# A change to a kernel

A Trainium2 kernel in Tile for eight cores. Each change is traced through the code before it is run; then its result is given, and at the end why.

## The inputs

From the reference program:

~~~python
kernel_name = 'mk_xattn_ffn_d1_seqx_r4_c97a85'
~~~

The reference program's inputs, by name, type and shape, before any split over the cores:

~~~text
x: bfloat16 [8, 512, 256]
ctx_1024: bfloat16 [8, 512, 256]
L0_xattn_w_igate: bfloat16 [4, 768]
L0_xattn_b_igate: bfloat16 [4]
L0_xattn_w_fgate: bfloat16 [4, 768]
L0_xattn_b_fgate: bfloat16 [4]
L0_xattn_ln_weight: bfloat16 [256]
L0_ffn_w_gate: bfloat16 [768, 256]
L0_ffn_w_up: bfloat16 [768, 256]
L0_ffn_w_down: bfloat16 [256, 768]
~~~

## The kernel

This version passes the check below.

~~~python
import math
import ml_dtypes
import numpy as np
import concourse.bass as bass
from concourse import mybir
from concourse.libnrt import CoreAddress
from concourse.replica_groups import get_dma_mask_from_physical, logical_to_physical_core_id
ALL = ("core_a", "core_b", "hbm")
GROUPS = [list(range(8))]
NEG = -1.0e30
SLOT = [1, 2, 3, 5, 6, 7]
def input_shard_spec():
    return {
        "x": (ALL, None, None),
        "ctx_1024": (ALL, None, None),
        "L0_ffn_w_down": (ALL, None),
    }
def _consts():
    eye = np.eye(128, dtype=np.float32)
    tri = np.triu(np.ones((128, 128), np.float32))
    mean = np.zeros((128, 2, 4), np.float32)
    for k in range(2):
        for e in range(2):
            mean[e * 64:e * 64 + 64, k, 2 * k + e] = 1.0 / 64
    cb = np.concatenate([eye, np.where(tri > 0, 0.0, NEG), tri, np.ones((128, 128)), mean.reshape(128, 8)], axis=1)
    rows = np.zeros((2, 4, 1796), np.float32)
    for h in range(4):
        rows[:, h, h * 128:(h + 1) * 128] = 1.0
        rows[:, h, 512 + h * 128:512 + (h + 1) * 128] = -1.0
        o = 1024 + (h // 2) * 128 + (h % 2) * 64
        rows[:, h, o:o + 64] = 1.0
        rows[:, h, 256 + o:256 + o + 64] = -1.0
        rows[:, h, 1664 + h] = 1.0
    rows[:, :, 1536:1664] = -1.0
    rows[:, :, 1668:1796] = 1.0
    neg = np.zeros((8, 1), np.float32)
    neg[4:] = -1.0
    return (eye, cb.astype(ml_dtypes.bfloat16), rows.reshape(8, 1796).astype(ml_dtypes.bfloat16), neg)
def kernel(tc, ins, outs):
    nc = tc.nc
    dt = mybir.dt
    f32, bf, i16, u16 = dt.float32, dt.bfloat16, dt.int16, dt.uint16
    OP, AF, AX = mybir.AluOpType, mybir.ActivationFunctionType, mybir.AxisListType
    V, S, G, T = nc.vector, nc.scalar, nc.gpsimd, nc.tensor
    x, ctx = ins["x"], ins["ctx_1024"]
    out = outs[0]
    cf_np, cb_np, c8_np, ng_np = _consts()
    cf_d = nc.inline_tensor(cf_np, name="const_f32")
    cb_d = nc.inline_tensor(cb_np, name="const_bf16")
    c8_d = nc.inline_tensor(c8_np, name="const_rows")
    ng_d = nc.inline_tensor(ng_np, name="const_neg")
    pid = nc.sync.partition_id()
    with tc.sbuf_pool(name="sb", bufs=1) as sb, tc.psum_pool(name="ps", bufs=1) as ps, \
            tc.sbuf_pool(name="wk", bufs=2) as wk:
        def tile(shape, dtype, name, pool=sb, **kw):
            return pool.tile(shape, dtype, name=name, **kw)
        def psA(shape, dtype=f32, name="psa"):
            return ps.tile(shape, dtype, name=name, tag="A", bufs=1)
        def psB(shape, dtype=f32, name="psb"):
            return ps.tile(shape, dtype, name=name, tag="B", bufs=2)
        def psC(shape, dtype=f32, name="psc"):
            return ps.tile(shape, dtype, name=name, tag="C", bufs=1)
        def psY(shape, dtype=f32, name="psy"):
            return ps.tile(shape, dtype, name=name, tag="Y", bufs=2)
        def psH(shape, dtype=f32, name="psh"):
            return ps.tile(shape, dtype, name=name, tag="H", bufs=2)
        xb = tile([128, 4, 256], bf, "xb")
        cx = tile([128, 4, 256], bf, "cx")
        cfs = tile([128, 128], f32, "cfs")
        cbs = tile([128, cb_np.shape[1]], bf, "cbs")
        c8s = tile([8, c8_np.shape[1]], bf, "c8s")
        ngs = tile([8, 1], f32, "ngs")
        wif = tile([8, 768], bf, "wif")
        brow = tile([1, 8], bf, "brow")
        x_v = x[0].rearrange("(c p) d -> p c d", p=128)
        c_v = ctx[0].rearrange("(c p) d -> p c d", p=128)
        lnw = tile([128, 256], bf, "lnw")
        wgu = tile([128, 2, 256], bf, "wgu")
        wd = tile([32, 768], bf, "wd")
        row = (pid * 6 // 8) * 128
        nc.sync.dma_start(out=xb[:, 0:2], in_=x_v[:, 0:2])
        nc.scalar.dma_start(out=cx[:], in_=c_v)
        nc.gpsimd.dma_start(out=cbs[:], in_=cb_d[:])
        nc.sync.dma_start(out=xb[:, 2:4], in_=x_v[:, 2:4])
        nc.scalar.dma_start(out=wif[0:4, :], in_=ins["L0_xattn_w_igate"][:, :])
        nc.scalar.dma_start(out=wif[4:8, :], in_=ins["L0_xattn_w_fgate"][:, :])
        S.preload_act_table_set("natural_log_exp_and_others")
        nc.sync.dma_start(out=wgu[:, 0, :], in_=ins["L0_ffn_w_gate"][bass.ds(row, 128), :])
        nc.sync.dma_start(out=wgu[:, 1, :], in_=ins["L0_ffn_w_up"][bass.ds(row, 128), :])
        nc.sync.dma_start(out=wd[:], in_=ins["L0_ffn_w_down"][:, :])
        nc.gpsimd.dma_start(out=cfs[:], in_=cf_d[:])
        nc.sync.dma_start(out=brow[:, 0:4], in_=ins["L0_xattn_b_igate"][:].unsqueeze(0))
        nc.sync.dma_start(out=brow[:, 4:8], in_=ins["L0_xattn_b_fgate"][:].unsqueeze(0))
        nc.gpsimd.dma_start(out=c8s[:], in_=c8_d[:])
        nc.gpsimd.dma_start(out=ngs[:], in_=ng_d[:])
        nc.gpsimd.dma_start(out=lnw[:], in_=ins["L0_xattn_ln_weight"][:].unsqueeze(0).to_broadcast([128, 256]))
        idf = cfs[:]
        idb, maskb, trib, oneb = (cbs[:, i * 128:(i + 1) * 128] for i in range(4))
        mean8 = cbs[:, 512:520].rearrange("p (k h) -> p k h", k=2)
        selc = c8s[:, 0:512]
        negsel = c8s[:, 512:1024].rearrange("k (h m) -> k h m", h=4)
        selp = c8s[:, 1024:1280].rearrange("k (h m) -> k h m", h=2)
        negselp = c8s[:, 1280:1536].rearrange("k (h m) -> k h m", h=2)
        negone8 = c8s[:, 1536:1664]
        eye8 = c8s[:, 1664:1668]
        warm = tile([128, 512], bf, "warm")
        V.memset(warm[:], 0.0)
        def keep_warm(n, pool_):
            dm = pool_([128, 512], f32, "dm")
            for _ in range(n):
                T.matmul(dm[:], lhsT=warm[:, 0:128], rhs=warm[:], start=True, stop=True)
        big8 = tile([8, 128], f32, "big8")
        V.memset(big8[:], -3.0e38)
        kTz = tile([128, 4, 512], bf, "kTz")
        V.memset(kTz[64:128, 0:4:2, :], 0.0)
        V.memset(kTz[0:64, 1:4:2, :], 0.0)
        sbd = tile([128, 3, 2, 2, 129], bf, "sbd")
        G.memset(sbd[:], 0.0)
        va = tile([128, 4, 4, 129], bf, "va")
        V.memset(va[:, :, :, 128:129], 1.0)
        cc = tile([128, 4], f32, "cc")
        V.memset(cc[:, 0:1], 1e-5)
        V.memset(cc[:, 3:4], 32768.0)
        V.memset(cc[:, 1:2], math.log(8.0))
        V.memset(cc[:, 2:3], math.log(math.sqrt(64e-5) * 8e-6))
        kps = [psC([128, 512], bf, "kps0"), psY([128, 512], bf, "kps1")]
        kT = tile([128, 2, 512], bf, "kT")
        wps = psA([128, 6, 8], bf, "wps")
        wT = tile([128, 6, 8], bf, "wT")
        st = tile([128, 4, 6], f32, "st")
        mv = tile([128, 4, 2], f32, "mv")
        xc = tile([128, 4, 256], bf, "xc")
        xps = [psH([128, 512], bf, f"xps{k}") for k in range(2)]
        xT = tile([128, 2, 512], bf, "xT")
        lnv = tile([128, 4], f32, "lnv")
        rstd = tile([128, 4], f32, "rstd")
        eb = tile([128, 4], f32, "eb")
        gp = psY([128, 3, 4, 8], f32, "gp")
        z = tile([128, 4, 8], f32, "z")
        na = tile([128, 4, 4], f32, "na")
        lf = tile([128, 4, 4], f32, "lf")
        lfs = tile([128, 2, 4, 4], bf, "lfs")
        ac = tile([128, 4, 2, 4], f32, "ac")
        asp = tile([128, 4, 2, 4], bf, "asp")
        pc = tile([128, 4, 4], f32, "pc")
        m = tile([8, 512], f32, "m")
        mh = tile([8, 512], bf, "mh")
        m8 = tile([8, 512], bf, "m8")
        a8 = tile([8, 512], bf, "a8")
        en = tile([128, 4, 4], f32, "en")
        lnh = tile([128, 4], f32, "lnh")
        w1 = tile([128, 256], f32, "w1")
        vm = tile([128, 4, 4], f32, "vm")
        rm = tile([8, 3, 4], bf, "rm")
        mr = m8[:, 127:511:128]
        wl = tile([128, 6, 4], f32, "wl")
        kw = tile([128, 6, 4, 64], bf, "kw")
        rt = tile([128, 2, 384], bf, "rt")
        qs = tile([128, 2, 384], bf, "qs")
        qkb = tile([128, 4, 4, 128], bf, "qkb")
        x1 = tile([128, 4, 256], f32, "x1")
        hm = tile([128, 4], f32, "hm")
        sh = tile([128, 704], bf, "sh")
        wall = tile([128, 8, 704], bf, "wall")
        def cs_(c):
            return slice(c * 128, (c + 1) * 128)
        class Quant:
            def __init__(self, w, nb, parts, nm):
                self.nb, self.parts, self.wv = nb, parts, w.rearrange("p (b e) -> p b e", e=32)
                self.am = tile([parts, nb], f32, "am" + nm)
                self.sc = tile([parts, nb], f32, "sc" + nm)
                self.iv = tile([parts, nb], f32, "iv" + nm)
                self.qi = tile([parts, nb, 32], i16, "qi" + nm)
                self.qb = tile([parts, nb, 32], bf, "qb" + nm)
                self.dq = tile([parts, nb, 32], bf, "dq" + nm)
            def bc(self, t):
                return t[:].unsqueeze(2).to_broadcast([self.parts, self.nb, 32])
            def amax(self):
                V.tensor_reduce(self.am[:], self.wv, AX.X, OP.max, apply_absolute_value=True)
            def scale(self):
                V.tensor_scalar(self.sc[:], self.am[:], 1.0 / 7.0, 1e-12, OP.mult, OP.max)
            def recip(self):
                V.reciprocal(self.iv[:], self.sc[:])
            def quant(self):
                V.tensor_tensor(self.qi[:], self.wv, self.bc(self.iv), OP.mult)
            def clip(self):
                V.tensor_scalar(self.qb[:], self.qi[:], -8.0, 7.0, OP.max, OP.min)
            def dequant(self):
                G.tensor_tensor(self.dq[:], self.qb[:], self.bc(self.sc), OP.mult)
            def flat(self):
                return self.dq[:].rearrange("p b e -> p (b e)")
        qg = Quant(wgu[:].rearrange("p a b -> p (a b)"), 16, 128, "g")
        qd = Quant(wd[:], 24, 32, "d")
        def w_transpose():
            gps = psC([128, 4, 128], bf, "gps")
            for a in range(4):
                T.transpose(gps[:, a, :], qg.flat()[:, a * 128:(a + 1) * 128], idb)
            S.copy(sh[:, 0:512], gps[:].rearrange("p a b -> p (a b)"))
            dps = psC([128, 6, 32], bf, "dps")
            for a in range(6):
                T.transpose(dps[:, a, :], qd.flat()[:, a * 128:(a + 1) * 128], idb[0:32, 0:32])
            S.copy(sh[:, 512:704], dps[:].rearrange("p a b -> p (a b)"))
        def w_gather():
            with tc.collective(replica_groups=GROUPS, shared_outs=[wall[:]], sems=1) as col:
                inc = col.remote_dma_broadcast_einops(wall[:], sh[:], remote_sem=col.sems[0], repeat="R p c -> S p R c")
                col.wait_inc(col.sems[0], inc, acquire=[wall[:]])
        def gm_local(parts, nm):
            loc = tile([128, 1], f32, "loc" + nm)
            V.tensor_reduce(loc[:], parts, AX.X, OP.max)
            tp = psA([128, 128], f32, "tp" + nm)
            T.matmul(tp[:], lhsT=loc[:].to_broadcast([128, 128]), rhs=idf, start=True, stop=True)
            return tp
        def gm_send(tp, nm):
            l1 = tile([128, 1], f32, "l1" + nm)
            V.tensor_reduce(l1[:], tp[:], AX.X, OP.max)
            ev = tile([128, 8], f32, "ev" + nm)
            with tc.collective(replica_groups=GROUPS, shared_outs=[ev[:]], sems=1) as col:
                inc = col.remote_dma_broadcast_einops(ev[:], l1[:], remote_sem=col.sems[0], repeat="R p c -> S p (R c)")
                col.wait_inc(col.sems[0], inc, acquire=[ev[:]])
            return ev
        def gm_scale(ev, nm, floor):
            jk = tile([128, 8], f32, "jk" + nm)
            s_ = tile([128, 1], f32, "scl" + nm)
            V.tensor_scalar(jk[:], ev[:], 1.0 / 32767.0, floor, OP.mult, OP.max, accum_out=s_[:])
            i_ = tile([128, 1], f32, "inv" + nm)
            V.reciprocal(i_[:], s_[:])
            return s_, i_
        gf = tile([128, 6, 512], f32, "gf")
        uf = tile([128, 6, 512], f32, "uf")
        gm = tile([128, 6], f32, "gm")
        um = tile([128, 6], f32, "um")
        hsg = tile([128, 1], f32, "hsg")
        gq = tile([128, 6, 512], i16, "gq")
        th = tile([128, 6, 512], f32, "th")
        sq = tile([128, 6, 512], u16, "sq")
        pf = tile([128, 6, 512], f32, "pf")
        uq = tile([128, 6, 512], i16, "uq")
        uqa = tile([128, 6, 512], i16, "uqa")
        pm = tile([128, 6], f32, "pm")
        f1 = tile([128, 1], f32, "f1")
        e1 = tile([128, 1], f32, "e1")
        pq = tile([128, 6, 512], i16, "pq")
        pqa = tile([128, 6, 512], i16, "pqa")
        om = tile([128, 6], f32, "om")
        f2 = tile([128, 1], f32, "f2")
        e2 = tile([128, 1], f32, "e2")
        so = tile([128, 1], f32, "so")
        oi = gq
        oq = tile([128, 6, 512], bf, "oq")
        ob = [tile([128, 256], bf, f"ob{c}") for c in range(4)]
        every = [tile([128, 8, 256], bf, f"every{c}") for c in range(4)]
        ring = [psB, psB, psC, psY, psY, psH]
        ring2 = [psB, psB, psC, psY]
        pts = {}
        def mm(mat, ic):
            pts[mat, ic] = pt = ring[ic]([128, 512], f32, f"gu{mat}{ic}")
            for k in range(2):
                T.matmul(pt[:], lhsT=wall[:, SLOT[ic], (mat * 2 + k) * 128:(mat * 2 + k + 1) * 128], rhs=xq[:, k, :],
                         start=(k == 0), stop=(k == 1))
            S.copy((gf, uf)[mat][:, ic, :], pt[:])
        def mx(mat, ic):
            V.tensor_reduce((gm, um)[mat][:, ic:ic + 1], pts[mat, ic][:], AX.X, OP.max, apply_absolute_value=True)
        def f_gq(ic):
            if ic == 0:
                S.activation(gq[:, ic, :], gf[:, ic, :], AF.Copy, scale=igv[:])
            else:
                G.tensor_scalar(gq[:, ic, :], gf[:, ic, :], igv[:], 1.0, OP.mult, OP.mult)
        def f_th(ic):
            S.activation(th[:, ic, :], gq[:, ic, :], AF.Tanh, scale=hsg[:])
        def f_sq(ic):
            if ic == 5:
                S.activation(sq[:, ic, :], th[:, ic, :], AF.Identity, scale=32768.0, bias=cc[:, 3:4])
            else:
                (V if ic == 0 else G).tensor_scalar(sq[:, ic, :], th[:, ic, :], 32768.0, 32768.0, OP.mult, OP.add)
        def f_pf(ic):
            V.tensor_tensor(pf[:, ic, :], gq[:, ic, :], sq[:, ic, :], OP.mult)
        def f_pm(ic):
            V.tensor_reduce(pm[:, ic:ic + 1], pf[:, ic, :], AX.X, OP.max, apply_absolute_value=True)
        def f_uqa(ic):
            S.activation(uqa[:, ic, :], uf[:, ic, :], AF.Abs, scale=iuv[:])
        def f_uq(ic):
            V.tensor_scalar(uq[:, ic, :], uf[:, ic, :], iuv[:], None, OP.mult)
        ENG = {mybir.EngineType.PE, mybir.EngineType.DVE, mybir.EngineType.Activation, mybir.EngineType.Pool}
        with tc.manual_schedule(engines=ENG):
            keep_warm(7, psB)
            for k in range(2):
                for c in range(4):
                    T.transpose(kps[k][:, cs_(c)], cx[:, c, k * 128:(k + 1) * 128], idb)
                S.copy(kT[:, k, :], kps[k][:])
                for e in range(2):
                    r = slice(e * 64, e * 64 + 64)
                    G.tensor_copy(kTz[r, 2 * k + e, :], kT[r, k, :])
            def ln_c(c):
                V.tensor_scalar(xc[:, c, :], xb[:, c, :], mv[:, c, 0:1], None, OP.subtract)
                for k in range(2):
                    T.transpose(xps[k][:, cs_(c)], xc[:, c, k * 128:(k + 1) * 128], idb)
            V.bn_stats(out=st[:, 0, :], in_=xb[:, 0, :])
            V.bn_stats(out=st[:, 1, :], in_=xb[:, 1, :])
            V.bn_aggr(out=mv[:, 0, :], in_=st[:, 0, :])
            V.bn_stats(out=st[:, 2, :], in_=xb[:, 2, :])
            V.bn_aggr(out=mv[:, 1, :], in_=st[:, 1, :])
            ln_c(0)
            V.bn_stats(out=st[:, 3, :], in_=xb[:, 3, :])
            ln_c(1)
            V.bn_aggr(out=mv[:, 2, :], in_=st[:, 2, :])
            V.bn_aggr(out=mv[:, 3, :], in_=st[:, 3, :])
            ln_c(2)
            ln_c(3)
            for k in range(6):
                T.transpose(wps[:, k, :], wif[:, k * 128:(k + 1) * 128], idb[0:8, 0:8])
            S.activation(lnv[:], mv[:, :, 1], AF.Ln, bias=cc[:, 0:1])
            V.tensor_copy(xT[:, 0, :], xps[0][:])
            S.copy(xT[:, 1, :], xps[1][:])
            V.tensor_copy(wT[:], wps[:])
            qg.amax()
            S.activation(rstd[:], lnv[:], AF.Exp, scale=-0.5)
            S.activation(eb[:], lnv[:], AF.Exp, scale=0.5, bias=cc[:, 2:3])
            keep_warm(2, psB)
            for c in range(4):
                T.matmul(gp[:, 0, c, :], lhsT=oneb[0:1, :], rhs=brow[:], start=(c == 0), stop=False)
                for k in range(4):
                    T.matmul(gp[:, 0, c, :], lhsT=kT[:, k % 2, cs_(c)], rhs=wT[:, 2 + k, :], start=False, stop=False)
            for c in range(4):
                for k in range(2):
                    T.matmul(gp[:, 1, c, :], lhsT=xT[:, k, cs_(c)], rhs=wT[:, k, :], start=False, stop=False)
            for c in range(4):
                for k in range(2):
                    T.matmul(gp[:, 2, c, 0:4], lhsT=kT[:, k, cs_(c)], rhs=mean8[:, k, :], start=False,
                             stop=(c == 3 and k == 1))
            V.tensor_scalar(lnh[:], lnv[:], -0.5, None, OP.mult)
            qg.scale()
            V.tensor_tensor(z[:], gp[:, 1], rstd[:].unsqueeze(2).to_broadcast([128, 4, 8]), OP.mult)
            qg.recip()
            V.tensor_tensor(z[:], gp[:, 0], z[:], OP.add)
            V.scalar_tensor_tensor(na[:], z[:, :, 4:8], -1.0, z[:, :, 4:8], OP.mult, OP.min)
            S.activation(na[:], na[:], AF.Exp)
            S.activation(na[:], na[:], AF.Ln, bias=1.0)
            V.tensor_copy(vm[:], gp[:, 2, :, 0:4])
            qg.quant()
            V.scalar_tensor_tensor(lfs[:, 0], z[:, :, 4:8], 0.0, na[:], OP.min, OP.subtract)
            V.scalar_tensor_tensor(lf[:], z[:, :, 4:8], 0.0, na[:], OP.min, OP.subtract)
            V.tensor_tensor(lfs[:, 1], lf[:], lfs[:, 0], OP.subtract)
            def scores(c, pool_):
                qk = pool_([128, 4, 128], f32, "qk")
                for h in range(4):
                    T.matmul(qk[:, h, :], lhsT=kTz[:, h, cs_(c)], rhs=xT[:, h // 2, cs_(c)], start=(h == 0), stop=(h == 3))
                S.copy(qkb[:, c], qk[:])
            lgs = {}
            def lg_mask(c):
                lgs[c] = psB([128, 4, 128], f32, "lg")
                T.matmul(lgs[c][:], lhsT=idb, rhs=maskb.unsqueeze(1).to_broadcast([128, 4, 128]), start=True, stop=False)
            def lg_a(c):
                T.matmul(lgs[c][:].rearrange("p h s -> p (h s)"), lhsT=a8[:, cs_(c)], rhs=selc, start=False, stop=False)
            def lg_m(c):
                for h in range(4):
                    T.matmul(lgs[c][:, h, :], lhsT=negsel[:, h, :], rhs=m8[:, cs_(c)], start=False, stop=(h == 3))
            scores(0, psH)
            scores(1, psC)
            scores(2, psH)
            pp = psY([128, 4, 4], f32, "pp")
            for part in range(2):
                T.matmul(pp[:], lhsT=trib, rhs=lfs[:, part], start=(part == 0), stop=False)
                for c in range(3):
                    T.matmul(pp[:, c + 1:4, :], lhsT=oneb,
                             rhs=lfs[:, part, c:c + 1, :].to_broadcast([128, 3 - c, 4]), start=False,
                             stop=(part == 1 and c == 2))
            lg_mask(0)
            lg_mask(1)
            qg.clip()
            qd.amax()
            V.tensor_tensor(ac[:], z[:, :, 0:4].unsqueeze(2).to_broadcast([128, 4, 2, 4]),
                            pp[:].unsqueeze(2).to_broadcast([128, 4, 2, 4]), OP.subtract)
            arp = psA([8, 512], f32, "arp")
            aps = psY([8, 512], bf, "aps")
            for c in range(4):
                T.transpose(arp[:, cs_(c)], ac[:, c].rearrange("p a h -> p (a h)"), idf)
            V.tensor_copy(asp[:, :, 0, :], ac[:, :, 0, :])
            V.tensor_tensor(asp[:, :, 1, :], ac[:, :, 0, :], asp[:, :, 0, :], OP.subtract)
            for c in range(4):
                T.transpose(aps[:, cs_(c)], asp[:, c].rearrange("p a h -> p (a h)"), idb)
            qd.scale()
            qd.recip()
            def scan(c):
                V.tensor_tensor_scan(m[:, cs_(c)], arp[:, cs_(c)], big8[:], m[:, c * 128 - 1:c * 128] if c else -3.0e38,
                                     OP.max, OP.max)
                S.copy(mh[:, cs_(c)], m[:, cs_(c)])
            def split(c):
                V.scalar_tensor_tensor(m8[:, cs_(c)], mh[:, cs_(c)], ngs[:], m[:, cs_(c)], OP.mult, OP.add)
            scan(0)
            S.copy(a8[:], aps[:])
            scan(1)
            split(0)
            scan(2)
            split(1)
            scan(3)
            split(2)
            S.copy(pc[:], pp[:])
            lg_a(0)
            lg_a(1)
            lg_m(0)
            lg_m(1)
            split(3)
            mc = psY([128, 4, 4], f32, "mc")
            def values(c):
                G.tensor_tensor(va[:, c, :, 0:64], cx[:, c, :].rearrange("p (h d) -> p h d", h=4),
                                vm[:, c, :].unsqueeze(2).to_broadcast([128, 4, 64]), OP.subtract)
                G.tensor_tensor(va[:, c, :, 64:128], va[:, c, :, 0:64], w1[:].rearrange("p (h d) -> p h d", h=4), OP.mult)
            G.tensor_scalar(w1[:], lnw[:], 1.0, 1.0, OP.mult, OP.add)
            values(0)
            values(1)
            qg.dequant()
            values(2)
            values(3)
            exs, cts, ys, sns, nns, vss, m2s, hxs = ({} for _ in range(8))
            hT = []
            def st_ex(c):
                exs[c] = tile([128, 4, 128], bf, f"ex{c}")
                S.activation(exs[c][:], lgs[c][:], AF.Exp)
            def st_ct(c):
                cts[c] = tile([128, 4, 128], bf, f"ct{c}")
                V.tensor_tensor(cts[c][:], exs[c][:], qkb[:, c], OP.mult)
            def st_y(c):
                ys[c] = y = psY([128, 4, 128], f32, "y")
                sns[c] = sn = psA([128, 4], f32, "sn")
                if c:
                    for p in range(2):
                        qc = qs[:, p, (c - 1) * 128:c * 128]
                        T.matmul(y[:, 2 * p:2 * p + 2, :], lhsT=qc, rhs=sbd[:, c - 1, p, :, 0:128], start=(p == 0), stop=False)
                        T.matmul(sn[:, 2 * p:2 * p + 2], lhsT=qc, rhs=sbd[:, c - 1, p, :, 128], start=(p == 0), stop=False)
                for h in range(4):
                    T.matmul(y[:, h, :], lhsT=cts[c][:, h, :], rhs=va[:, c, h, 0:128], start=(c == 0 and h == 0), stop=(h == 3))
                    T.matmul(sn[:, h:h + 1], lhsT=cts[c][:, h, :], rhs=va[:, c, h, 128:129], start=(c == 0 and h == 0), stop=(h == 3))
            def st_n(c):
                ysq = tile([128, 4, 64], f32, "ysq", wk)
                nn = tile([128, 4], f32, "nn", wk)
                vss[c] = vs = tile([128, 4], f32, "vs", wk)
                S.activation(ysq[:], ys[c][:, :, 0:64], AF.Square)
                V.scalar_tensor_tensor(nn[:], sns[c][:], -1.0, en[:, c, :], OP.mult, OP.max)
                V.tensor_tensor(nn[:], sns[c][:], nn[:], OP.max)
                S.activation(nn[:], nn[:], AF.Square, scale=math.sqrt(64e-5), bias=eb[:, c:c + 1])
                V.tensor_reduce(vs[:], ysq[:], AX.X, OP.add)
                V.tensor_tensor(vs[:], vs[:], nn[:], OP.add)
                S.activation(vs[:], vs[:], AF.Ln, scale=1.0 / 64)
                S.activation(vs[:], vs[:], AF.Exp, scale=-0.5)
            def st_x1(c):
                if c < 3:
                    yw = tile([128, 4, 64], f32, "yw", wk)
                    V.tensor_tensor(yw[:], ys[c][:, :, 64:128], vss[c][:].unsqueeze(2).to_broadcast([128, 4, 64]), OP.mult)
                    G.tensor_tensor(x1[:, c, :], yw[:].rearrange("p h d -> p (h d)"), xb[:, c, :], OP.add)
                    return
                for h in range(4):
                    hs = slice(h * 64, (h + 1) * 64)
                    V.scalar_tensor_tensor(x1[:, c, hs], ys[c][:, h, 64:128], vss[c][:, h:h + 1], xb[:, c, hs], OP.mult, OP.add)
            def st_bn(c):
                s2 = tile([128, 6], f32, "s2", wk)
                m2 = tile([128, 2], f32, "m2", wk)
                r2 = tile([128, 1], f32, "r2", wk)
                m2s[c] = (m2, r2)
                V.bn_stats(out=s2[:], in_=x1[:, c, :])
                V.bn_aggr(out=m2[:], in_=s2[:])
                S.activation(r2[:], m2[:, 1:2], AF.Ln, bias=cc[:, 0:1])
                S.activation(r2[:], r2[:], AF.Exp, scale=-0.5)
            def st_hx(c):
                m2, r2 = m2s[c]
                hxs[c] = hx = tile([128, 256], f32, "hx", wk)
                if not hT:
                    hT.extend(psH([128, 512], f32, f"hT{k}") for k in range(2))
                if c < 3:
                    nmr = tile([128, 1], f32, "nmr", wk)
                    G.tensor_scalar(nmr[:], m2[:, 0:1], r2[:], -1.0, OP.mult, OP.mult)
                    G.tensor_scalar(hx[:], x1[:, c, :], r2[:], nmr[:], OP.mult, OP.add)
                else:
                    V.tensor_scalar(hx[:], x1[:, c, :], m2[:, 0:1], r2[:], OP.subtract, OP.mult)
            def st_hm(c):
                V.tensor_reduce(hm[:, c:c + 1], hxs[c][:], AX.X, OP.max, apply_absolute_value=True)
            def st_hT(c):
                for k in range(2):
                    T.transpose(hT[k][:, cs_(c)], hxs[c][:, k * 128:(k + 1) * 128], idf)
            def st_kw(i, engs):
                o = i * (i - 1) // 2
                for j in range(i):
                    engs[j].tensor_tensor(kw[:, o + j, :, :], cx[:, j, :].rearrange("p (h d) -> p h d", h=4),
                                          wl[:, o + j, :].unsqueeze(2).to_broadcast([128, 4, 64]), OP.mult)
            def st_state(i):
                o = i * (i - 1) // 2
                for p in range(2):
                    sp = psC([128, 2, 129], f32, "sp")
                    for j in range(i):
                        T.matmul(sp[:], lhsT=kw[:, o + j, 2 * p:2 * p + 2, :].rearrange("p h d -> p (h d)"),
                                 rhs=va[:, j, 2 * p:2 * p + 2, :], start=(j == 0), stop=(j == i - 1))
                    S.copy(sbd[0:64, i - 1, p, 0, :], sp[0:64, 0, :])
                    S.copy(sbd[64:128, i - 1, p, 1, :], sp[64:128, 1, :])
            st_ex(0)
            V.tensor_tensor(rm[:], mr.unsqueeze(2).to_broadcast([8, 3, 4]),
                            eye8.unsqueeze(1).to_broadcast([8, 3, 4]), OP.mult)
            st_ex(1)
            st_ct(0)
            for c in range(4):
                T.matmul(mc[:, c, :], lhsT=m8[:, cs_(c)], rhs=eye8, start=(c == 0), stop=(c == 3))
            rb = psA([128, 3, 4], f32, "rb")
            T.matmul(rb[:], lhsT=negone8, rhs=rm[:].rearrange("k i h -> k (i h)"), start=True, stop=True)
            for i in range(1, 4):
                o = i * (i - 1) // 2
                V.tensor_tensor(wl[:, o:o + i, :], ac[:, 0:i, 0, :], rb[:, i - 1:i, :].to_broadcast([128, i, 4]), OP.add)
            V.tensor_tensor(en[:], pc[:], mc[:], OP.add)
            V.tensor_tensor(en[:], en[:], lnh[:].unsqueeze(2).to_broadcast([128, 4, 4]), OP.add)
            S.activation(wl[:], wl[:], AF.Exp)
            S.activation(en[:], en[:], AF.Exp, scale=-1.0, bias=cc[:, 1:2])
            st_y(0)
            rps = []
            for p in range(2):
                rp = psH([128, 384], f32, "rtp")
                T.matmul(rp[:], lhsT=negselp[:, p, :], rhs=m8[:, 128:512], start=True, stop=False)
                T.matmul(rp[:].rearrange("p (i s) -> p i s", i=3), lhsT=selp[:, p, :],
                         rhs=mr.unsqueeze(2).to_broadcast([8, 3, 128]), start=False, stop=True)
                rps.append(rp)
            st_ct(1)
            st_kw(1, [V])
            qd.quant()
            qd.clip()
            qd.dequant()
            st_n(0)
            S.activation(rt[:, 0, :], rps[0][:], AF.Exp)
            S.activation(rt[:, 1, :], rps[1][:], AF.Exp)
            st_state(1)
            lg_mask(2)
            lg_a(2)
            lg_m(2)
            st_ex(2)
            w_transpose()
            w_gather()
            V.tensor_tensor(qs[:], xT[:, :, 128:512], rt[:], OP.mult)
            scores(3, psC)
            st_kw(2, [V, G])
            st_y(1)
            lg_mask(3)
            lg_a(3)
            lg_m(3)
            st_x1(0)
            st_ct(2)
            st_n(1)
            st_ex(3)
            st_state(2)
            st_kw(3, [V, G, G])
            st_y(2)
            st_bn(0)
            st_x1(1)
            st_n(2)
            st_state(3)
            st_ct(3)
            st_hx(0)
            st_y(3)
            st_bn(1)
            st_x1(2)
            st_n(3)
            st_hx(1)
            st_hT(0)
            st_hm(0)
            st_x1(3)
            st_bn(2)
            st_hx(2)
            st_hT(1)
            st_bn(3)
            st_hm(1)
            st_hx(3)
            st_hT(2)
            st_hT(3)
            st_hm(2)
            st_hm(3)
            S.preload_act_table_set("exp_and_others")
            sx, ix = gm_scale(gm_send(gm_local(hm[:], "x"), "x"), "x", 1e-12)
            xi = tile([128, 2, 512], i16, "xi")
            xq = tile([128, 2, 512], bf, "xq")
            S.activation(xi[:, 0, :], hT[0][:], AF.Copy, scale=ix[:])
            V.tensor_scalar(xi[:, 1, :], hT[1][:], ix[:], None, OP.mult)
            for k in range(2):
                V.tensor_scalar(xq[:, k, :], xi[:, k, :], sx[:], None, OP.mult)
            for ic in range(6):
                mm(0, ic)
                mx(0, ic)
            for ic in range(5):
                mm(1, ic)
            tpg = gm_local(gm[:], "g")
            mx(1, 0)
            evg = gm_send(tpg, "g")
            mm(1, 5)
            mx(1, 1)
            mx(1, 2)
            sg, igv = gm_scale(evg, "g", 1e-12)
            V.tensor_scalar(hsg[:], sg[:], 0.5, None, OP.mult)
            f_gq(0)
            f_gq(1)
            f_gq(2)
            f_th(0)
            f_th(1)
            mx(1, 3)
            mx(1, 4)
            mx(1, 5)
            tpu = gm_local(um[:], "u")
            f_sq(0)
            f_pf(0)
            evu = gm_send(tpu, "u")
            f_sq(1)
            f_gq(3)
            f_th(2)
            f_pm(0)
            f_sq(2)
            f_gq(4)
            f_th(3)
            f_pf(1)
            f_pm(1)
            su, iuv = gm_scale(evu, "u", 1e-12)
            f_sq(3)
            f_gq(5)
            f_th(4)
            f_pf(2)
            f_pm(2)
            f_uqa(0)
            f_sq(4)
            f_th(5)
            f_pf(3)
            f_pm(3)
            f_sq(5)
            f_uqa(1)
            f_pf(4)
            f_pm(4)
            f_uqa(2)
            f_uqa(3)
            f_pf(5)
            f_pm(5)
            f_uqa(4)
            f_uqa(5)
            tpp = gm_local(pm[:], "p")
            V.tensor_scalar(f1[:], sg[:], 1.0 / 65536.0, None, OP.mult)
            V.tensor_scalar(e1[:], sg[:], 1e12 / 65536.0, None, OP.mult)
            V.reciprocal(e1[:], e1[:])
            evp = gm_send(tpp, "p")
            for ic in range(6):
                f_uq(ic)
            sp_, cp = gm_scale(evp, "p", e1[:])
            for ic in range(6):
                S.activation(pqa[:, ic, :], pf[:, ic, :], AF.Abs, scale=cp[:])
                G.tensor_scalar(pq[:, ic, :], pf[:, ic, :], cp[:], 1.0, OP.mult, OP.mult)
                jo = tile([128, 512], bf, "jo", wk)
                V.tensor_tensor_reduce(jo[:], pqa[:, ic, :], uqa[:, ic, :], 1.0, 0.0, OP.mult, OP.max, om[:, ic:ic + 1])
            tpo = gm_local(om[:], "o")
            V.scalar_tensor_tensor(f2[:], sp_[:], f1[:], su[:], OP.mult, OP.mult)
            V.tensor_scalar(e2[:], f2[:], 1e12, None, OP.mult)
            V.reciprocal(e2[:], e2[:])
            evo = gm_send(tpo, "o")
            for c in range(2):
                cs = cs_(c)
                V.tensor_tensor(gf[:, :, cs], pq[:, :, cs], uq[:, :, cs], OP.mult)
            s_o, co = gm_scale(evo, "o", e2[:])
            def quant_o(c):
                cs = cs_(c)
                if c < 2:
                    V.tensor_scalar(oi[:, :, cs], gf[:, :, cs], co[:], None, OP.mult)
                else:
                    V.scalar_tensor_tensor(oi[:, :, cs], pq[:, :, cs], co[:], uq[:, :, cs], OP.mult, OP.mult)
                S.copy(oq[:, :, cs], oi[:, :, cs])
            def down(c):
                pts[c] = pt = ring2[c]([128, 256], f32, f"dn{c}")
                for ic in range(6):
                    T.matmul(pt[:], lhsT=oq[:, ic, cs_(c)], rhs=wall[:, :, 512 + ic * 32:512 + (ic + 1) * 32],
                             start=(ic == 0), stop=(ic == 5))
            def final(c):
                V.scalar_tensor_tensor(ob[c][:], pts[c][:], so[:], x1[:, c, :], OP.mult, OP.add)
            quant_o(0)
            V.tensor_tensor(so[:], s_o[:], f2[:], OP.mult)
            quant_o(1)
            down(0)
            quant_o(2)
            final(0)
            down(1)
            quant_o(3)
            final(1)
            down(2)
            final(2)
            down(3)
            final(3)
        with tc.collective(replica_groups=GROUPS, shared_outs=[e[:] for e in every], sems=4) as col:
            for arm in tc.SwitchCoreId([mybir.EngineType.Pool], n=128):
                rank = arm.logical % 8
                base = arm.logical - rank
                root = logical_to_physical_core_id(base, 0)
                if rank:
                    peer = CoreAddress.from_physical(root)
                    mask = get_dma_mask_from_physical(logical_to_physical_core_id(arm.logical, 0), root)
                    for c in range(4):
                        col.remote_dma(every[c][:, rank], ob[c][:], remote_sem=col.sems[c], pid=peer.pnc,
                                       routing_id=peer.rid, dma_engine_mask=mask)
                else:
                    tot = sum(bin(get_dma_mask_from_physical(logical_to_physical_core_id(base + r, 0), root)).count("1")
                              for r in range(1, 8))
                    col.wait_entry_barrier(synchronizes=[e[:] for e in every])
                    for c in range(4):
                        col.wait_inc(col.sems[c], tot, acquire=[every[c][:]])
        out_v = out.rearrange("r (c p) d -> c p r d", p=128)
        with tc.If(pid == 0):
            for c in range(4):
                nc.sync.dma_start(out=out_v[c, :, 0, :], in_=ob[c][:])
            for c in range(4):
                nc.sync.dma_start(out=out_v[c, :, 1:8, :], in_=every[c][:, 1:8, :])
~~~

## The check

Each version is built for the chip and then run in the instruction-level simulator with its race detector on. The run must end, and the outputs must be finite and agree with the reference within bounds. A version can fail by a data race, a semaphore race, a deadlock, NaN or inf, wrong values, a read of memory that it has not written, or a refusal by the build. The simulator fills memory that was never written with NaN and refuses most reads of bytes that still belong to an earlier tile. Tile gives a tile its slot at its first write; tiles of one tag take their slots in the order in which the code first writes them, while other ready work may be reordered; a deadlock over slots is found when the kernel is built.

## Change 1, to the kernel above

~~~diff
--- before.py
+++ after.py
@@ -51,7 +51,7 @@
     ng_d = nc.inline_tensor(ng_np, name="const_neg")
     pid = nc.sync.partition_id()
     with tc.sbuf_pool(name="sb", bufs=1) as sb, tc.psum_pool(name="ps", bufs=1) as ps, \
-            tc.sbuf_pool(name="wk", bufs=2) as wk:
+            tc.sbuf_pool(name="wk", bufs=2) as wkp:
         def tile(shape, dtype, name, pool=sb, **kw):
             return pool.tile(shape, dtype, name=name, **kw)
         def psA(shape, dtype=f32, name="psa"):
@@ -71,7 +71,8 @@
         c8s = tile([8, c8_np.shape[1]], bf, "c8s")
         ngs = tile([8, 1], f32, "ngs")
         wif = tile([8, 768], bf, "wif")
-        brow = tile([1, 8], bf, "brow")
+        brow = tile([1, 12], bf, "brow")
+        V.memset(brow[:, 8:12], 0.0)
         x_v = x[0].rearrange("(c p) d -> p c d", p=128)
         c_v = ctx[0].rearrange("(c p) d -> p c d", p=128)
         lnw = tile([128, 256], bf, "lnw")
@@ -79,12 +80,13 @@
         wd = tile([32, 768], bf, "wd")
         row = (pid * 6 // 8) * 128
         nc.sync.dma_start(out=xb[:, 0:2], in_=x_v[:, 0:2])
+        nc.gpsimd.dma_start(out=cbs[:, 0:128], in_=cb_d[:, 0:128])
+        nc.scalar.dma_start(out=wif[0:4, :], in_=ins["L0_xattn_w_igate"][:, :])
+        nc.sync.dma_start(out=xb[:, 2:4], in_=x_v[:, 2:4])
         nc.scalar.dma_start(out=cx[:], in_=c_v)
-        nc.gpsimd.dma_start(out=cbs[:], in_=cb_d[:])
-        nc.sync.dma_start(out=xb[:, 2:4], in_=x_v[:, 2:4])
-        nc.scalar.dma_start(out=wif[0:4, :], in_=ins["L0_xattn_w_igate"][:, :])
         nc.scalar.dma_start(out=wif[4:8, :], in_=ins["L0_xattn_w_fgate"][:, :])
         S.preload_act_table_set("natural_log_exp_and_others")
+        nc.gpsimd.dma_start(out=cbs[:, 128:], in_=cb_d[:, 128:])
         nc.sync.dma_start(out=wgu[:, 0, :], in_=ins["L0_ffn_w_gate"][bass.ds(row, 128), :])
         nc.sync.dma_start(out=wgu[:, 1, :], in_=ins["L0_ffn_w_up"][bass.ds(row, 128), :])
         nc.sync.dma_start(out=wd[:], in_=ins["L0_ffn_w_down"][:, :])
@@ -135,7 +137,8 @@
         lnv = tile([128, 4], f32, "lnv")
         rstd = tile([128, 4], f32, "rstd")
         eb = tile([128, 4], f32, "eb")
-        gp = psY([128, 3, 4, 8], f32, "gp")
+        gp = psY([128, 2, 4, 12], f32, "gp")
+        wk = tile([128, 2, 12], bf, "wk")
         z = tile([128, 4, 8], f32, "z")
         na = tile([128, 4, 4], f32, "na")
         lf = tile([128, 4, 4], f32, "lf")
@@ -312,30 +315,31 @@
             V.tensor_copy(xT[:, 0, :], xps[0][:])
             S.copy(xT[:, 1, :], xps[1][:])
             V.tensor_copy(wT[:], wps[:])
+            V.tensor_copy(wk[:, :, 0:8], wT[:, 2:4, :])
+            V.tensor_copy(wk[:, :, 8:12], mean8)
             qg.amax()
+            qd.amax()
             S.activation(rstd[:], lnv[:], AF.Exp, scale=-0.5)
             S.activation(eb[:], lnv[:], AF.Exp, scale=0.5, bias=cc[:, 2:3])
-            keep_warm(2, psB)
-            for c in range(4):
-                T.matmul(gp[:, 0, c, :], lhsT=oneb[0:1, :], rhs=brow[:], start=(c == 0), stop=False)
-                for k in range(4):
-                    T.matmul(gp[:, 0, c, :], lhsT=kT[:, k % 2, cs_(c)], rhs=wT[:, 2 + k, :], start=False, stop=False)
+            T.matmul(gp[:, 0], lhsT=oneb[0:1, :], rhs=brow[:].unsqueeze(1).to_broadcast([1, 4, 12]),
+                     start=True, stop=False)
             for c in range(4):
                 for k in range(2):
-                    T.matmul(gp[:, 1, c, :], lhsT=xT[:, k, cs_(c)], rhs=wT[:, k, :], start=False, stop=False)
+                    T.matmul(gp[:, 0, c, :], lhsT=kT[:, k, cs_(c)], rhs=wk[:, k, :], start=False, stop=False)
+                    T.matmul(gp[:, 0, c, 0:8], lhsT=kT[:, k, cs_(c)], rhs=wT[:, 4 + k, :], start=False, stop=False)
             for c in range(4):
                 for k in range(2):
-                    T.matmul(gp[:, 2, c, 0:4], lhsT=kT[:, k, cs_(c)], rhs=mean8[:, k, :], start=False,
+                    T.matmul(gp[:, 1, c, 0:8], lhsT=xT[:, k, cs_(c)], rhs=wT[:, k, :], start=False,
                              stop=(c == 3 and k == 1))
             V.tensor_scalar(lnh[:], lnv[:], -0.5, None, OP.mult)
             qg.scale()
-            V.tensor_tensor(z[:], gp[:, 1], rstd[:].unsqueeze(2).to_broadcast([128, 4, 8]), OP.mult)
+            V.tensor_tensor(z[:], gp[:, 1, :, 0:8], rstd[:].unsqueeze(2).to_broadcast([128, 4, 8]), OP.mult)
             qg.recip()
-            V.tensor_tensor(z[:], gp[:, 0], z[:], OP.add)
+            V.tensor_tensor(z[:], gp[:, 0, :, 0:8], z[:], OP.add)
             V.scalar_tensor_tensor(na[:], z[:, :, 4:8], -1.0, z[:, :, 4:8], OP.mult, OP.min)
             S.activation(na[:], na[:], AF.Exp)
             S.activation(na[:], na[:], AF.Ln, bias=1.0)
-            V.tensor_copy(vm[:], gp[:, 2, :, 0:4])
+            V.tensor_copy(vm[:], gp[:, 0, :, 8:12])
             qg.quant()
             V.scalar_tensor_tensor(lfs[:, 0], z[:, :, 4:8], 0.0, na[:], OP.min, OP.subtract)
             V.scalar_tensor_tensor(lf[:], z[:, :, 4:8], 0.0, na[:], OP.min, OP.subtract)
@@ -355,6 +359,7 @@
                 for h in range(4):
                     T.matmul(lgs[c][:, h, :], lhsT=negsel[:, h, :], rhs=m8[:, cs_(c)], start=False, stop=(h == 3))
             scores(0, psH)
+            scores(3, psA)
             scores(1, psC)
             scores(2, psH)
             pp = psY([128, 4, 4], f32, "pp")
@@ -367,7 +372,6 @@
             lg_mask(0)
             lg_mask(1)
             qg.clip()
-            qd.amax()
             V.tensor_tensor(ac[:], z[:, :, 0:4].unsqueeze(2).to_broadcast([128, 4, 2, 4]),
                             pp[:].unsqueeze(2).to_broadcast([128, 4, 2, 4]), OP.subtract)
             arp = psA([8, 512], f32, "arp")
@@ -380,6 +384,7 @@
                 T.transpose(aps[:, cs_(c)], asp[:, c].rearrange("p a h -> p (a h)"), idb)
             qd.scale()
             qd.recip()
+            qd.quant()
             def scan(c):
                 V.tensor_tensor_scan(m[:, cs_(c)], arp[:, cs_(c)], big8[:], m[:, c * 128 - 1:c * 128] if c else -3.0e38,
                                      OP.max, OP.max)
@@ -431,20 +436,22 @@
                     T.matmul(y[:, h, :], lhsT=cts[c][:, h, :], rhs=va[:, c, h, 0:128], start=(c == 0 and h == 0), stop=(h == 3))
                     T.matmul(sn[:, h:h + 1], lhsT=cts[c][:, h, :], rhs=va[:, c, h, 128:129], start=(c == 0 and h == 0), stop=(h == 3))
             def st_n(c):
-                ysq = tile([128, 4, 64], f32, "ysq", wk)
-                nn = tile([128, 4], f32, "nn", wk)
-                vss[c] = vs = tile([128, 4], f32, "vs", wk)
+                ysq = tile([128, 4, 64], f32, "ysq", wkp)
+                nn = tile([128, 4], f32, "nn", wkp)
+                vss[c] = vs = tile([128, 4], f32, "vs", wkp)
                 S.activation(ysq[:], ys[c][:, :, 0:64], AF.Square)
                 V.scalar_tensor_tensor(nn[:], sns[c][:], -1.0, en[:, c, :], OP.mult, OP.max)
                 V.tensor_tensor(nn[:], sns[c][:], nn[:], OP.max)
                 S.activation(nn[:], nn[:], AF.Square, scale=math.sqrt(64e-5), bias=eb[:, c:c + 1])
                 V.tensor_reduce(vs[:], ysq[:], AX.X, OP.add)
                 V.tensor_tensor(vs[:], vs[:], nn[:], OP.add)
+            def st_n2(c):
+                vs = vss[c]
                 S.activation(vs[:], vs[:], AF.Ln, scale=1.0 / 64)
                 S.activation(vs[:], vs[:], AF.Exp, scale=-0.5)
             def st_x1(c):
                 if c < 3:
-                    yw = tile([128, 4, 64], f32, "yw", wk)
+                    yw = tile([128, 4, 64], f32, "yw", wkp)
                     V.tensor_tensor(yw[:], ys[c][:, :, 64:128], vss[c][:].unsqueeze(2).to_broadcast([128, 4, 64]), OP.mult)
                     G.tensor_tensor(x1[:, c, :], yw[:].rearrange("p h d -> p (h d)"), xb[:, c, :], OP.add)
                     return
@@ -452,9 +459,9 @@
                     hs = slice(h * 64, (h + 1) * 64)
                     V.scalar_tensor_tensor(x1[:, c, hs], ys[c][:, h, 64:128], vss[c][:, h:h + 1], xb[:, c, hs], OP.mult, OP.add)
             def st_bn(c):
-                s2 = tile([128, 6], f32, "s2", wk)
-                m2 = tile([128, 2], f32, "m2", wk)
-                r2 = tile([128, 1], f32, "r2", wk)
+                s2 = tile([128, 6], f32, "s2", wkp)
+                m2 = tile([128, 2], f32, "m2", wkp)
+                r2 = tile([128, 1], f32, "r2", wkp)
                 m2s[c] = (m2, r2)
                 V.bn_stats(out=s2[:], in_=x1[:, c, :])
                 V.bn_aggr(out=m2[:], in_=s2[:])
@@ -462,11 +469,11 @@
                 S.activation(r2[:], r2[:], AF.Exp, scale=-0.5)
             def st_hx(c):
                 m2, r2 = m2s[c]
-                hxs[c] = hx = tile([128, 256], f32, "hx", wk)
+                hxs[c] = hx = tile([128, 256], f32, "hx", wkp)
                 if not hT:
                     hT.extend(psH([128, 512], f32, f"hT{k}") for k in range(2))
                 if c < 3:
-                    nmr = tile([128, 1], f32, "nmr", wk)
+                    nmr = tile([128, 1], f32, "nmr", wkp)
                     G.tensor_scalar(nmr[:], m2[:, 0:1], r2[:], -1.0, OP.mult, OP.mult)
                     G.tensor_scalar(hx[:], x1[:, c, :], r2[:], nmr[:], OP.mult, OP.add)
                 else:
@@ -484,7 +491,7 @@
             def st_state(i):
                 o = i * (i - 1) // 2
                 for p in range(2):
-                    sp = psC([128, 2, 129], f32, "sp")
+                    sp = (psC if i == 3 else psH)([128, 2, 129], f32, "sp")
                     for j in range(i):
                         T.matmul(sp[:], lhsT=kw[:, o + j, 2 * p:2 * p + 2, :].rearrange("p h d -> p (h d)"),
                                  rhs=va[:, j, 2 * p:2 * p + 2, :], start=(j == 0), stop=(j == i - 1))
@@ -493,20 +500,13 @@
             st_ex(0)
             V.tensor_tensor(rm[:], mr.unsqueeze(2).to_broadcast([8, 3, 4]),
                             eye8.unsqueeze(1).to_broadcast([8, 3, 4]), OP.mult)
+            qd.clip()
+            qd.dequant()
             st_ex(1)
-            st_ct(0)
+            rb = psA([128, 3, 4], f32, "rb")
+            T.matmul(rb[:], lhsT=negone8, rhs=rm[:].rearrange("k i h -> k (i h)"), start=True, stop=True)
             for c in range(4):
                 T.matmul(mc[:, c, :], lhsT=m8[:, cs_(c)], rhs=eye8, start=(c == 0), stop=(c == 3))
-            rb = psA([128, 3, 4], f32, "rb")
-            T.matmul(rb[:], lhsT=negone8, rhs=rm[:].rearrange("k i h -> k (i h)"), start=True, stop=True)
-            for i in range(1, 4):
-                o = i * (i - 1) // 2
-                V.tensor_tensor(wl[:, o:o + i, :], ac[:, 0:i, 0, :], rb[:, i - 1:i, :].to_broadcast([128, i, 4]), OP.add)
-            V.tensor_tensor(en[:], pc[:], mc[:], OP.add)
-            V.tensor_tensor(en[:], en[:], lnh[:].unsqueeze(2).to_broadcast([128, 4, 4]), OP.add)
-            S.activation(wl[:], wl[:], AF.Exp)
-            S.activation(en[:], en[:], AF.Exp, scale=-1.0, bias=cc[:, 1:2])
-            st_y(0)
             rps = []
             for p in range(2):
                 rp = psH([128, 384], f32, "rtp")
@@ -514,58 +514,67 @@
                 T.matmul(rp[:].rearrange("p (i s) -> p i s", i=3), lhsT=selp[:, p, :],
                          rhs=mr.unsqueeze(2).to_broadcast([8, 3, 128]), start=False, stop=True)
                 rps.append(rp)
+            for i in range(1, 4):
+                o = i * (i - 1) // 2
+                V.tensor_tensor(wl[:, o:o + i, :], ac[:, 0:i, 0, :], rb[:, i - 1:i, :].to_broadcast([128, i, 4]), OP.add)
+            V.tensor_tensor(en[:], pc[:], mc[:], OP.add)
+            st_ct(0)
+            V.tensor_tensor(en[:], en[:], lnh[:].unsqueeze(2).to_broadcast([128, 4, 4]), OP.add)
+            S.activation(wl[:], wl[:], AF.Exp)
+            S.activation(en[:], en[:], AF.Exp, scale=-1.0, bias=cc[:, 1:2])
+            st_y(0)
+            for p in range(2):
+                S.activation(rt[:, p, :], rps[p][:], AF.Exp)
             st_ct(1)
             st_kw(1, [V])
-            qd.quant()
-            qd.clip()
-            qd.dequant()
-            st_n(0)
-            S.activation(rt[:, 0, :], rps[0][:], AF.Exp)
-            S.activation(rt[:, 1, :], rps[1][:], AF.Exp)
-            st_state(1)
+            st_kw(2, [V, G])
             lg_mask(2)
             lg_a(2)
             lg_m(2)
+            st_n(0)
+            V.tensor_tensor(qs[:], xT[:, :, 128:512], rt[:], OP.mult)
+            st_state(1)
+            st_n2(0)
             st_ex(2)
-            w_transpose()
-            w_gather()
-            V.tensor_tensor(qs[:], xT[:, :, 128:512], rt[:], OP.mult)
-            scores(3, psC)
-            st_kw(2, [V, G])
+            st_x1(0)
             st_y(1)
             lg_mask(3)
             lg_a(3)
             lg_m(3)
-            st_x1(0)
+            st_kw(3, [V, G, G])
+            st_n(1)
+            st_state(2)
             st_ct(2)
-            st_n(1)
+            st_n2(1)
             st_ex(3)
-            st_state(2)
-            st_kw(3, [V, G, G])
-            st_y(2)
             st_bn(0)
             st_x1(1)
+            st_y(2)
+            w_transpose()
+            st_hx(0)
             st_n(2)
             st_state(3)
             st_ct(3)
-            st_hx(0)
-            st_y(3)
+            st_n2(2)
+            w_gather()
             st_bn(1)
             st_x1(2)
+            st_y(3)
+            st_hm(0)
+            st_hT(0)
+            st_hx(1)
+            st_bn(2)
             st_n(3)
-            st_hx(1)
-            st_hT(0)
-            st_hm(0)
+            st_n2(3)
+            st_hm(1)
+            st_hT(1)
+            st_hx(2)
             st_x1(3)
-            st_bn(2)
-            st_hx(2)
-            st_hT(1)
             st_bn(3)
-            st_hm(1)
+            st_hm(2)
+            st_hT(2)
             st_hx(3)
-            st_hT(2)
             st_hT(3)
-            st_hm(2)
             st_hm(3)
             S.preload_act_table_set("exp_and_others")
             sx, ix = gm_scale(gm_send(gm_local(hm[:], "x"), "x"), "x", 1e-12)
@@ -641,7 +650,7 @@
             for ic in range(6):
                 S.activation(pqa[:, ic, :], pf[:, ic, :], AF.Abs, scale=cp[:])
                 G.tensor_scalar(pq[:, ic, :], pf[:, ic, :], cp[:], 1.0, OP.mult, OP.mult)
-                jo = tile([128, 512], bf, "jo", wk)
+                jo = tile([128, 512], bf, "jo", wkp)
                 V.tensor_tensor_reduce(jo[:], pqa[:, ic, :], uqa[:, ic, :], 1.0, 0.0, OP.mult, OP.max, om[:, ic:ic + 1])
             tpo = gm_local(om[:], "o")
             V.scalar_tensor_tensor(f2[:], sp_[:], f1[:], su[:], OP.mult, OP.mult)
~~~

### Trace

1. Hunks in order.
 - Pool variable `wk` becomes `wkp`; `brow` grows to [1, 12], with `V.memset(brow[:, 8:12], 0.0)`.
 - Input DMAs are reordered; `cbs` is loaded in two pieces, 0:128 and 128:.
 - `gp` becomes [128, 2, 4, 12]; new SBUF tile `wk` [128, 2, 12].
 - Gate matmuls are merged; `keep_warm(2, psB)` goes; `qd.amax` moves up; the readers of `gp` are re-indexed.
 - `scores(3, psA)` moves up from tag C to tag A; `qd.quant` moves up.
 - `st_n` is split by `st_n2`; `st_state` uses H for i = 1, 2 and C for i = 3.
 - The stage order is rewritten: `rb` before `mc`, `rtp` earlier, `w_transpose` and `w_gather` later.

2. Names. Could a helper still take `wk` as a pool? The pool users are `ysq, nn, vs, yw, s2, m2, r2, hx, nmr, jo`, and the diff gives `wkp` to all ten. The other uses of `wk` are the two `V.tensor_copy(wk...)` and `rhs=wk[:, k, :]`, which want the tile. Closed.

3. Inputs. `cbs` has 128·4 + 8 = 520 columns. The pieces 0:128 and 128:520 cover it without overlap, so `idb`, `maskb`, `trib`, `oneb` and `mean8` each have a writer. `brow` columns 0:4 and 4:8 come from DMAs and 8:12 from the memset, so the K=1 matmul reads 12 written elements. `wk[:, :, 0:8]` comes from `wT[:, 2:4, :]` and `wk[:, :, 8:12]` from `mean8` [128, 2, 4]: 24 of 24 columns written, after `V.tensor_copy(wT[:], wps[:])` on the same engine, with Tile tracking the dependency.

4. Gate values. The old context sum took `wT` rows 2, 3, 4, 5 against `kT` halves 0, 1, 0, 1. For k=0 the new loop uses `wk[:,0]` (row 2) and `wT[:,4]`; for k=1, `wk[:,1]` (row 3) and `wT[:,5]`. The pairs match. Columns 8:12 accumulate `mean8` over both halves onto the bias row's zeros, which is the old `gp[:, 2]`.

5. Does accumulation in `gp` survive one `start=True`? The Trainium skill's PSUM page says `first_mm` clears the written bits of the whole bank in the quadrants written, and later matmuls overwrite clear columns and add to set ones. The first matmul writes 4·12 = 48 columns and sets them. `gp[:, 1, c, 0:8]` at k=0 finds clear bits and overwrites; at k=1 it adds. No second start comes. Columns `gp[:, 1, :, 8:12]` are never written, but the only read of that half is `gp[:, 1, :, 0:8]`. The size is 384 bytes, one bank. `z` reads 0:8 and `vm` reads 8:12 of half 0. Values agree.

6. Tag A, one slot. First writes run `wps`, `qk3`, `arp`, `rb`, `sn0`..`sn3`, `tpx`. `qk3` waits for the V copy into `wT`. `arp` waits for the S copy into `qkb[:, 3]`; that copy follows the `na` activations, which need only `gp`, earlier on PE. Could `rb` before `sn0` block? `rb` waits for the four scans, and `rm` needs columns 127, 255 and 383 of `m8`, ready after `split(2)`. V reads `rb` into `wl` before `st_ct(0)`, and only then does PE reach `st_y(0)`. `sn1` waits for V's `st_n(0)`, which needs nothing after `sn0`. No cycle.

7. Tag H, two slots: `xps0, xps1, qk0, qk2, rtp0, rtp1, sp` ×4, `hT0, hT1`, later `gu`. `sp` of state 1 waits for the S reads of `rps`, placed before `st_n(0)`. State 2 waits for state 1's S copies. Is `hT` a trap, being requested inside `st_hx(0)`? It is first written in `st_hT(0)`; between those points `st_state(3)` takes psC, not H, so order and slots agree.

8. Tag C, one slot: `kps0, qk1, gps, dps, sp, sp` (state 3). `gps` and `dps` are released by S copies queued after `st_bn(0)`. Those activations wait for V `bn_stats`, which waits for G writing `x1[:, 0]`; nothing there needs PE beyond `gps`. State 3 follows. Closed.

9. Tag Y, two slots: `kps1, gp, pp, aps, mc, y0, y1, y2, y3`. `y0` replaces `pp` (S read into `pc`), `y1` replaces `mc` (V read into `en`). `y2` replaces `y0`, whose last reader is `st_x1(0)`, queued before `st_y(1)`. `y3` replaces `y1`, released by `st_x1(1)`, before `st_y(2)`. Tag B: `dm, lg0, lg1, lg2, lg3`; `lg2` and `lg3` wait for `st_ex(0)` and `st_ex(1)`, both earlier on S.

10. Cross-engine middle trip, c=1. PE `st_y(1)` wants `sbd[:, 0]` from S, `qs` from V and `cts[1]`. V makes `st_ct(1)`, both kw stages, `st_n(0)`, `qs`; `qs` needs `rt`, which S makes before `st_n(0)`. `st_n2(0)` follows state 1's copies, and `st_x1(0)` on V needs only that. State 2 needs `kw` from V and G, issued before `st_n(0)`. `st_y(2)` needs `sbd[:, 1]`, `qs` and `st_ct(2)`. Progress is acyclic.

11. Pool `wkp`, two slots per tag. `vs2` (written in `st_n(2)`) needs `vs0` freed by `st_x1(0)`; `vs3` needs `st_x1(1)`: both earlier. `m2`/`r2` of `st_bn(2)` need `st_hx(0)`, and those of `st_bn(3)` need `st_hx(1)`; both precede. `hx2` comes after `st_hm(0)` and `st_hT(0)`; `hx3` after `st_hm(1)` and `st_hT(1)`. Last trip: G runs `x1(1), hx0, x1(2), hx1, hx2`, while V runs `bn1, yw2, hm0, bn2, ..., hm1, x1(3), bn3, hm2, hx3`. `hm0` waits for `hx0`, which needs only `bn0`. `bn2` waits for G's `x1(2)`, fed by `yw2` earlier on V; that op is queued before `hx1`. Closed.

12. The moved quantization of `wd`: V runs `amax`, `scale`, `recip`, `quant`, `clip` in that order, and G `dequant` follows `clip`. `w_transpose` reads it later. `w_gather` reads `sh`, filled by both S copies before it, and lies before any `mm` on every core alike. The DMA of `wd` is only awaited earlier.

13. Engine legality: G touches no PSUM in the new lines; PSUM writes are PE's; `wk` copies are SBUF to SBUF. Two-input V reads of `gp` pair PSUM with SBUF, within the one-PSUM-input rule of the Trainium skill's PSUM page.

14. Weighing. The riskiest new access is `rb` taking the sole A slot before `sn0`, closed by `V.tensor_tensor(wl...)` standing before `st_ct(0)`. Next is the start-once accumulation in `gp`, closed by disjoint columns under one start. No fault was met, so the forecast is that the version passes.

Verdict before the run: it passes the check (chance of passing: 88 in 100).

### Result

The version passed the check.

## Why change 1 passed

A near version read memory that it had not written, or went out of bounds:

~~~text
concourse.bass_interp.WorkerFailure: Worker process crashed during simulation: 1 (exit code 1), 2 (exit code 1), 3 (exit code 1), 4 (exit code 1), 5 (exit code 1), 6 (exit code 1), 7 (exit code 1), 8 (exit code 1)
Worker 1 raised RuntimeError: Attempt to read data for sbuf tensor qbd_201 (id: 68) accessed memory that's uninitialized
(The other workers' errors are in this exception's `raised`, and on stderr.)
~~~

From that version to this one:

~~~diff
--- before.py
+++ after.py
@@ -417,5 +417,4 @@
             values(2)
             values(3)
-            qd.dequant()
             exs, cts, ys, sns, nns, vss, m2s, hxs = ({} for _ in range(8))
             hT = []
@@ -503,4 +502,5 @@
                             eye8.unsqueeze(1).to_broadcast([8, 3, 4]), OP.mult)
             qd.clip()
+            qd.dequant()
             st_ex(1)
             rb = psA([128, 3, 4], f32, "rb")
~~~

The place that could most easily have broken is the rewritten stage order around the quantization of `wd`, where each stage must follow the one that writes its operand. In this version `qd.amax()`, `qd.scale()`, `qd.recip()` and `qd.quant()` come earlier, `qd.clip()` stands after the `rm` product, and `qd.dequant()` stands directly below it. `clip` writes `self.qb` on the Vector queue; `dequant` reads `self.qb` and `self.sc` on the Pool queue. Because the write precedes the read in code order, Tile records a read-after-write dependency and makes Pool wait.

The near version called `qd.dequant()` after `values(3)`, before `qd.clip()`. At that point nothing had written `qb`, so no dependency on the later `clip` could be formed, and Pool read fresh bytes. The message names exactly that tile: `qbd_201` is `"qb" + nm` with `nm` equal to `"d"`, reported as uninitialized. That a read-after-write dependency reaches only writes earlier in the code follows from Tile's tracking of access history; the message shows the read that results.

The two places that step 14 names close too: the single tag A slot, and the one `start=True` over `gp`.

On a chip. No chip run of this version is shown, and a pass in the simulator leaves that open.

The trace in hindsight. The forecast was right. The step that bears on the near version is step 12: `clip` in order, then "G `dequant` follows `clip`". The order it lists, `amax`, `scale`, `recip`, `quant`, `clip`, recounts correctly.

Step 10 holds in "`qs` needs `rt`, which S makes before `st_n(0)`": the `rt` activations stand above `st_n(0)`, and `qs` waits for them. The counts of 520 columns, 48 `gp` columns, 384 bytes and 24 `wk` columns recount correctly. Step 14 is false where it calls `rb` before `sn0` a new access: before the change, too, `rb` took the one A slot ahead of `st_y(0)`, and what the change adds to tag A is `qk3`. The single start over `gp` is not new either, since the old code started only in the bias matmul of `c == 0`.

The pass settles the doubts over slot order in tags A, H, C, Y and B and over `wkp`. Step 14 ranked `rb` as riskiest and left `dequant` out.

To carry over. When a change moves the stages of a multi-stage helper to separate places, check for each stage that the call writing its operand still stands earlier in the code, across engines as well as on one.
